# A change to a kernel

A Trainium2 kernel in raw Bass for eight cores. Each change is traced through the code before it is run; then its result is given, and at the end why.

## The inputs

From the reference program:

~~~python
kernel_name = 'mk_macaron_d2_jaxref_r8_d034b1'
~~~

The reference program's inputs, by name, type and shape, before any split over the cores:

~~~text
L0_attn_x: float32 [8, 256, 128]
L0_attn_Wqkv: float32 [384, 128]
L0_attn_Wproj: float32 [128, 128]
L0_attn_bproj: float32 [128]
L0_ffn_norm_g: float32 [128]
L0_ffn_norm_b: float32 [128]
L0_ffn_slot_g: float32 [128]
L0_ffn_slot_b: float32 [128]
L0_ffn_scale: float32 [1]
L0_ffn_slot_embeds: float32 [16, 64, 128]
L0_ffn_Wg: float32 [16, 128, 256]
L0_ffn_bg: float32 [16, 256]
L0_ffn_Wu: float32 [16, 128, 256]
L0_ffn_bu: float32 [16, 256]
L0_ffn_Wd: float32 [16, 256, 128]
L0_ffn_bd: float32 [16, 128]
L1_attn_Wq: float32 [128, 128]
L1_attn_Wk: float32 [128, 128]
L1_attn_Wv: float32 [128, 128]
L1_attn_Wo: float32 [128, 128]
L1_attn_bo: float32 [128]
L1_attn_proj: float32 [16, 32, 8]
L1_ffn_w1_w: float32 [512, 128]
L1_ffn_w1_s: float32 [512]
L1_ffn_w2_w: float32 [512, 128]
L1_ffn_w2_s: float32 [512]
L1_ffn_h1_w: float32 [512, 512]
L1_ffn_h1_s: float32 [512]
L1_ffn_h2_w: float32 [512, 512]
L1_ffn_h2_s: float32 [512]
L1_ffn_w3_w: float32 [128, 512]
L1_ffn_w3_s: float32 [128]
~~~

## The kernel

This version passes the check below. Parts that the changes do not touch are left out, as marked.

~~~python
from contextlib import ExitStack
import concourse.bass as bass
import concourse.mybir as mybir
import numpy as np
ALU = mybir.AluOpType
ACT = mybir.ActivationFunctionType
F32 = mybir.dt.float32
F32R = mybir.dt.float32r
BF16 = mybir.dt.bfloat16
I32 = mybir.dt.int32
U16 = mybir.dt.uint16
AX_X = mybir.AxisListType.X
AX_XY = mybir.AxisListType.XY
P = 128
CORES, SEQ, D = 8, 256, 128
PER = SEQ // P
EXPERTS, SLOTS, FE = 16, 64, 256
NSLOT = EXPERTS * SLOTS
ST = NSLOT // P
BANKS_L = ST // 2
EW = 3 * FE
W_BIAS, W_DOWN, PAIR = 2 * EW, 2 * EW + 2 * FE, 2 * EW + 2 * FE + D
HEADS, HD = 16, 8
FEAT = 32
HF = HEADS * FEAT
FG = HF // P
HG = HEADS // FG
QK_BANKS = ((0, 6), (1, 3))
NORM_BANK = (3, 2, 3, 3)
PHI_BANK = ((0, 1), (4, 5))
VA = HG * HD + HG
HID = 512
HK = HID // P
W12, H1 = 2 * HID, 2 * HID + HK * HID
H2 = H1 + HK * HID
FFW = H2 + HK * D
LOW = H2 // ST
LN_EPS = 1e-5
ATT_EPS = 1e-6
QK_SCALE = HD ** -0.5
MIXTURE_TILES = 13056
SLOT_BANK = ((2, 6), (3, 7))
DISP_BANK = (4, 5, 6, 4)
SUM_BANK = (7, 5, 7, 5)
ROWS_BY = ("PPAA", "VVAA")
TOKENS = PER * D
CHECKS_LA = 2
CHECKS_M1 = (0, 1, 2, 3, 4, 5)
CHECKED = 6
LEAD = 4
WARM = {"start": 14, "tokens": 6, "rows": 4, "slots": 2, "m0": 10, "la_kv": 2, "la_sums": 3, "la": 0, "m1": 10, "f0": 4, "fa_sums": 3, "fa": 8}
STAGES = ("m0", "la", "m1", "f0", "fa", "f1")
BEFORE = dict(zip(STAGES, ("ld",) + STAGES[:-1]))
LN_TOTALS = dict(moments=2 * PER, var=PER, rstd=PER, centred=PER, z0=1, z1=1, zturned=PER)
MOE_TOTALS = dict(
    zt0=1, zt1=1, affine=1, z_full=1, logits=BANKS_L, max_s=BANKS_L, exp=ST, rz=1, disp_turned=BANKS_L,
    disp_a=BANKS_L // 2, disp_b=BANKS_L // 2, slots=BANKS_L, slots_t=BANKS_L, max_part=PER, max_turned=1, negmax_n=1, shifted=BANKS_L,
    comb=BANKS_L, gate_up=ST, biased=ST, gelu=ST, hmid=ST, hturned=ST, hmid_t=ST, down=ST, eout=ST, combined=PER, zcol=PER)
FFN_TOTALS = dict(
    zhi=PER, zlo=PER, gate=HK, up=HK, silu=HK, mixed=HK, hidden0=HK, hidden1=HK, whole1=HK, whole2=HK, last=PER,
    **{f"{part}{layer}": HK for part in ("hi", "lo") for layer in range(2)})
TOTALS = {"m1": MOE_TOTALS, "f1": FFN_TOTALS}
EARLY = {}
LATE = {}
def columns(table, parts):
    at = 0
    for name, width in parts:
        table[name] = slice(at, at + width)
        at += width
    return at
N_EARLY = columns(EARLY, (("ident", P), ("norm_g", 1), ("norm_b", 1), ("slot_g", 1), ("slot_b", 1), ("scale", 1)))
N_LATE = columns(LATE, (("wqkv", 3 * D), ("wproj", D), ("headmask", D), ("bproj", D), ("bo", D), ("fw", 4 * D),
                        ("wqk_rows", 2 * D), ("proj_bd", HF), ("featmask", VA), ("ffn_s", 4 * HK), ("w3_s", D), ("headcols", HEADS)))
def as32(ap):
    return ap.bitcast(F32)
def build(nc, ins, out):
    with ExitStack() as ctx:
        def sb(name, shape, dtype=F32, scope=ctx):
            return scope.enter_context(nc.sbuf_tensor(name, shape, dtype))
        sems = {}
        def sem(name):
            stage, _, what = name.partition("_")
            if stage in STAGES and what in LN_TOTALS:
                name = f"ln_{what}"
            elif stage in ("m0", "m1", "f0", "f1") and what != "x":
                name = f"{stage[0]}_{what}"
            if name not in sems:
                sems[name] = ctx.enter_context(nc.semaphore(name))
            return sems[name]
        def earlier(name):
            stage, _, what = name.partition("_")
            if stage in STAGES and what in LN_TOTALS:
                return sum(LN_TOTALS[what] for before in STAGES[:STAGES.index(stage)] if what != "centred" or before not in ("m0", "fa"))
            return TOTALS[stage][what] if stage in TOTALS and what != "x" else 0
        def reached(name, value):
            return sem(name), value + earlier(name)
        class Steps:
            def __init__(self, name):
                self.sem, self.n = sem(name), earlier(name)
            def step(self):
                self.n += 1
                return self.sem, 1
        first = sb("first", [P, TOKENS + N_EARLY])
        x = first[:, 0:TOKENS].rearrange("p (i d) -> p i d", i=PER)
# ... lines 105 to 120 left out
        ffw = sb("ffw", [P, FFW])
# ... lines 122 to 134 left out
        gate_up = sb("gate_up", [P, LEAD, 2 * FE], F32, moe)
# ... lines 136 to 144 left out
        gate = sb("gate", [P, 2, FE], F32, moe)
# ... lines 146 to 172 left out
        fa_o = sb("fa_o", [P, PER, D], F32, fav)
        fa_ot = sb("fa_ot", [P, SEQ], F32, fav)
        fav.close()
        beyond = ExitStack()
        sb("mixture_tiles", [P, MIXTURE_TILES], F32, beyond)
        experts = ExitStack()
        wx = sb("wx", [P, ST, PAIR], F32, experts)
        experts.close()
        ffn = ExitStack()
        fz_hi = sb("fz_hi", [P, SEQ], F32R, ffn)
        fz_lo = sb("fz_lo", [P, SEQ], F32R, ffn)
        silu_out = sb("silu_out", [P, HK, SEQ], F32, ffn)
        act_whole = sb("act_whole", [P, 3, HK, SEQ], F32, ffn)
        act_hi = sb("act_hi", [P, 2, HK, SEQ], F32R, ffn)
        act_lo = sb("act_lo", [P, 2, HK, SEQ], F32R, ffn)
        ffn.close()
        beyond.close()
        ps = ctx.enter_context(nc.psum_tensor("ps", [P, 8, 512], F32))
        block = ctx.enter_context(nc.Block())
        def half(i):
            return slice(i * P, i * P + P)
        def lt(name):
            return late[:, LATE[name]]
        def early_col(name):
            return early[:, EARLY[name]]
        slot_rows = disp[:].rearrange("p k i n -> p (k i n)")[:, 0:NSLOT].rearrange("p (t d) -> p t d", t=ST)
        SH = ST // 2
        def rows_of(h, engine):
            return [h * SH + j for j in range(SH) if ROWS_BY[h][j] == engine]
        @block.sync
        def _(sp):
            for h in range(2):
                sp.dma_start(slot_rows[:, h * SH:h * SH + SH, :].rearrange("p t d -> p (t d)"), ins["slot_embeds"][h])\
                    .then_inc(sem(f"ld_slots{h}"), 16)
            for t in range(ST):
                sp.dma_start(wx[:, t, :], ins["wx"][t]).then_inc(sem(f"ld_pair{t}"), 16)
                if t == 0:
                    sp.dma_start(norm_rows[:], ins["norm_rows"]).then_inc(sem("ld_rows"), 16)
            sp.dma_start(late[:], ins["late"]).then_inc(sem("ld_late"), 16)
            sp.dma_start(ffw[:], ins["ffw"]).then_inc(sem("ld_ffw"), 16)
            view = out.rearrange("(t p) d -> p t d", p=P)
            sp.wait_ge(sem("f1_x"), 1)
            sp.dma_start(view[:, 0, :], x[:, 0, :]).then_inc(sem("stored"), 16)
            sp.wait_ge(sem("stored"), 16 * PER)
        @block.gpsimd
        def _(pool):
            def reciprocal_deviation(st):
                pool.wait_ge(*reached(f"{st}_var", PER))
                pool.tensor_tensor(rstd[st][:], var[st][:], half_power[:, 0:PER], ALU.pow).then_inc(sem(f"{st}_rstd"), PER)
            def affine_rows(st):
                gain, bias = (norm_rows[:, k * D:k * D + D].unsqueeze(1).broadcast_to([P, PER, D]) for k in range(2))
                if st == "m0":
                    pool.wait_ge(sem("ld_rows"), 16)
                    pool.wait_ge(sem("slot_normV1"), 2)
                for i in range(PER):
                    pool.wait_ge(*reached(f"{st}_z{i}", 1))
                pool.tensor_tensor(z_gained[:], z[st][:], gain, ALU.mult).then_inc(sem(f"{st}_affine"), 1)
                pool.wait_ge(*reached(f"{st}_affine", 1))
                pool.tensor_tensor(z_full[:], z_gained[:], bias, ALU.add).then_inc(sem(f"{st}_z_full"), 1)
            def with_bias(st, k, name):
                pool.wait_ge(sem(f"{BEFORE[st]}_x"), PER)
                if k == 0:
                    pool.wait_ge(sem("ld_late"), 16)
                pool.tensor_tensor(x_bias[:, k], x[:], lt(name).unsqueeze(1).broadcast_to([P, PER, D]), ALU.add)\
                    .then_inc(sem(f"{st}_xbias"), 1)
            pool.memset(half_power[:], -0.5).then_inc(sem("pool_const"), 1)
# ... lines 239 to 242 left out
            def slot_deviation(h):
                pool.wait_ge(sem("slot_var"), h + 1)
                cut = slice(h * SH, h * SH + SH)
                pool.tensor_tensor(slot_r[:, 1, cut], slot_r[:, 0, cut], half_power[:, 0:SH], ALU.pow).then_inc(sem("slot_rstd"), 1)
            def slot_norms(h):
                pool.wait_ge(sem("slot_shift"), h + 1)
                for t in rows_of(h, "P"):
                    pool.tensor_scalar(slot_rows[:, t, :], slot_rows[:, t, :], slot_r[:, 1, t:t + 1], slot_stat[:, t, 0:1], ALU.mult, ALU.add)\
                        .then_inc(sem(f"slot_normP{h}"), 1)
# ... lines 252 to 256 left out
            pool.wait_ge(sem("ld_late"), 16)
            pool.dma_start(ffw_hi[:], ins["ffw"][:, 0:H2]).then_inc(sem("ffw_hi"), 16)
            reciprocal_deviation("la")
            for i in range(PER):
# ... lines 261 to 269 left out
        def _(pe):
            def turn(dst, src):
                return pe.transpose(dst, src, ident)
            def keep_clock(bank, n):
                for _ in range(n):
                    pe.matmul(ps[:, bank, :], zeros[:, 0:P], zeros[:], start=True, stop=True, skip_group_check=True)
            def turn_tokens(st, banks):
                for i in range(PER):
                    pe.wait_ge(*reached(f"{st}_z{i}", 1))
                    turn(ps[:, banks[i], 0:P], z[st][:, i, :])\
                        .then_inc(sem(f"{st}_zturned"), 1)
            def turn_slot_rows(h):
                for j in range(SH):
                    who = ROWS_BY[h][j]
                    pe.wait_ge(sem(f"slot_norm{who}{h}"), ROWS_BY[h][:j + 1].count(who))
                    mm = turn(ps[:, SLOT_BANK[h][j // 2], half(j % 2)], slot_rows[:, h * SH + j, :])
                    if j % 2:
                        mm.then_inc(sem("slot_turned"), 1)
            def moe_tensor(st):
# ... lines 289 to 303 left out
                for k in range(BANKS_L):
                    if st == "m0":
                        if k == 2:
                            keep_clock(7, WARM["slots"])
                            turn_slot_rows(1)
                        pe.wait_ge(sem("slot_tV" if k % 2 else "slot_tA"), k // 2 + 1)
                    if st == "m1" and k == 3:
                        pe.wait_ge(sem("qk_feat"), 2)
# ... lines 312 to 316 left out
                def dispatch_ready(k):
                    pe.wait_ge(*reached(f"{st}_disp_b" if k < 2 else f"{st}_disp_a", k % 2 + 1))
                def turn_dispatch(k):
                    pe.wait_ge(*reached(f"{st}_exp", 2 * k + 2))
                    if k == 3:
                        dispatch_ready(0)
                    for i in range(PER):
                        for h in range(2):
                            mm = turn(ps[:, DISP_BANK[k], i * SEQ + h * P:i * SEQ + h * P + P], disp_t[:, 2 * k + h, half(i)])
                    mm.then_inc(sem(f"{st}_disp_turned"), 1)
                def slots(k):
                    dispatch_ready(k)
                    if k == 0:
                        pe.wait_ge(*reached(f"{st}_z_full", 1))
                    if k >= 2:
                        pe.wait_ge(*reached(f"{st}_slots_t", k - 1))
                    for i in range(PER):
                        mm = pe.matmul(ps[:, SUM_BANK[k], 0:2 * P], z_full[:, i, :], disp[:, k, i, :], start=i == 0, stop=i == PER - 1)
                    mm.then_inc(sem(f"{st}_slots"), 1)
# ... lines 336 to 357 left out
                def gate_and_up(t):
                    pe.wait_ge(*reached(f"{st}_slots_t", BANKS_L if t == 1 else t // 2 + 1))
                    if t >= 2:
                        pe.wait_ge(*reached(f"{st}_biased", t - 1))
                    if st == "m0":
                        pe.wait_ge(sem(f"ld_pair{t}"), 16)
                    for e in range(2):
                        mm = pe.matmul(ps[e * SLOTS:e * SLOTS + SLOTS, 4 + t % 2, :], slots_t[:, t * P + e * SLOTS:t * P + e * SLOTS + SLOTS],
                                       wx[:, t, e * EW:e * EW + 2 * FE], start=True, stop=True)
                    mm.then_inc(sem(f"{st}_gate_up"), 1)
                def turn_hidden(t):
                    pe.wait_ge(*reached(f"{st}_hmid", t + 1))
                    if t < 2:
                        pe.wait_ge(*reached(f"{st}_comb", t + 1))
                    else:
                        pe.wait_ge(*reached(f"{st}_hmid_t", t - 1))
                    for f in range(2):
                        mm = turn(ps[:, t % 2, half(f)], hmid[:, t % 2, half(f)])
                    mm.then_inc(sem(f"{st}_hturned"), 1)
# ... lines 377 to 418 left out
            def linear_attention_tensor(st):
# ... lines 420 to 422 left out
                for i in range(PER):
                    pe.wait_ge(sem(f"{st}_zt"), i + 1)
                    pe.matmul(ps[:, 2 + i, 0:D], la_zt[:, half(i)], wqkv[:, D:2 * D], start=True, stop=True).then_inc(sem(f"{st}_keys"), 1)
                pe.matmul(ps[:, 1, 0:SEQ], wqkv[:, 0:D], la_zt[:], start=True, stop=True).then_inc(sem(f"{st}_queries"), 1)
                for i in range(PER):
                    mm = pe.matmul(ps[:, 7, half(i)], la_zt[:, half(i)], wqkv[:, 2 * D:3 * D], start=True, stop=True)
                mm.then_inc(sem(f"{st}_values"), 1)
                pe.wait_ge(sem("den_rows"), 3)
                for i in range(PER):
                    pe.matmul(ps[:, 4 + i, 0:D + HEADS], den_rows[:, 0:P], den_rows[:, P:], start=True, stop=False, skip_group_check=True)
                pe.wait_ge(sem(f"{st}_v"), 1)
                pe.wait_ge(sem("la_ones"), 1)
# ... lines 435 to 439 left out
                pe.wait_ge(sem(f"{st}_qfeat"), 1)
                pe.wait_ge(sem(f"{st}_kv"), 2)
                for i in range(PER):
                    pe.matmul(ps[:, 4 + i, 0:D + HEADS], la_feat[:, 1, half(i)], la_kv[:], start=False, stop=True, skip_group_check=True)\
                        .then_inc(sem(f"{st}_sums"), 1)
                keep_clock(0, WARM["la_sums"])
                for i in range(PER):
                    pe.wait_ge(sem(f"{st}_o"), i + 1)
                    turn(ps[:, 2 + i, 0:P], la_o[:, i, :]).then_inc(sem(f"{st}_oturned"), 1)
                for i in range(PER):
                    pe.wait_ge(sem(f"{st}_ot"), i + 1)
                    pe.matmul(ps[:, 7 * i, 0:D], la_ot[:, half(i)], lt("wproj"), start=True, stop=True).then_inc(sem(f"{st}_projected"), 1)
                for k, bank in QK_BANKS:
                    pe.matmul(ps[:, bank, :], lt("wqk_rows")[:, k * D:k * D + D], lt("proj_bd"), start=True, stop=True).then_inc(sem("qk_feat_ps"), 1)
                keep_clock(1, WARM[st])
            def ffn_tensor(st):
                def network(exact):
                    w = ffw_hi if exact else ffw
                    view = (lambda ap: ap) if exact else as32
                    turn_tokens(st, (6, 7))
                    pe.wait_ge(*reached(f"{st}_zhi", PER))
                    for o in range(HK):
                        for bank, block in ((o, o), (4 + o, HK + o)):
                            pe.matmul(ps[:, bank, 0:SEQ], w[:, half(block)], view(fz_hi[:]), start=True, stop=False, skip_group_check=True)
                        pe.wait_ge(*reached(f"{st}_zlo", PER))
                        for bank, block, name in ((o, o, "gate"), (4 + o, HK + o, "up")):
                            pe.matmul(ps[:, bank, 0:SEQ], w[:, half(block)], view(fz_lo[:]), start=False, stop=True, skip_group_check=True)\
                                .then_inc(sem(f"{st}_{name}"), 1)
                    for layer in range(2):
                        def product(k, part, o):
                            at = (W12, H1)[layer] + k * HID + o * P
                            return pe.matmul(ps[:, 4 * layer + o, 0:SEQ], w[:, at:at + P], view(part[:, layer, k, :]),
                                             start=k == 0 and part is act_hi, stop=k == HK - 1 and part is act_lo, skip_group_check=True)
                        first = ((0, "hi"), (0, "lo"), (1, "hi")) if layer == 0 else ((0, "hi"), (1, "hi"), (0, "lo"))
                        for k, name in first + ((1, "lo"), (2, "hi"), (2, "lo")):
                            pe.wait_ge(*reached(f"{st}_{name}{layer}", k + 1))
                            for o in range(HK):
                                if (k, name) == (0, "hi"):
                                    pe.wait_ge(*reached(f"{st}_silu" if layer == 0 else f"{st}_mixed", o + 1))
                                product(k, act_hi if name == "hi" else act_lo, o)
                        pe.wait_ge(*reached(f"{st}_hi{layer}", HK))
                        pe.wait_ge(*reached(f"{st}_lo{layer}", HK))
                        for o in range(HK):
                            product(HK - 1, act_hi, o)
                            product(HK - 1, act_lo, o).then_inc(sem(f"{st}_hidden{layer}"), 1)
                if st == "f0":
                    pe.wait_ge(sem("inexact"), 1)
                    pe.wait_ge(sem("ffw_hi"), 16)
                any_low = pe.value_load(inexact[:], min_val=0, max_val=1)
                with pe.If(any_low != 0):
                    network(False)
                with pe.If(any_low == 0):
                    network(True)
                if st == "f0":
                    pe.wait_ge(sem("w3_scaled"), 1)
                for k in range(HK):
                    pe.wait_ge(*reached(f"{st}_whole2", k + 1))
                    for i in range(PER):
                        mm = pe.matmul(ps[:, i, 0:D], act_whole[:, 2, k, half(i)], ffw[:, H2 + k * D:H2 + k * D + D], start=k == 0, stop=k == HK - 1)
                        if k == HK - 1:
                            mm.then_inc(sem(f"{st}_last"), 1)
                if st != "f1":
                    keep_clock(2, WARM[st])
            def favor_tensor(st):
                fw = lt("fw")
                def transposed(k, tokens, bank):
                    pe.matmul(ps[:, bank, tokens], fw[:, k * D:k * D + D], fa_zt[:, tokens], start=True, stop=True).then_inc(sem(f"{st}_qk"), 1)
                def features(a):
                    pe.matmul(ps[:, 4 + a, :], fa_zt[:, half(a % 2)], qk_feat[:, a // 2, :], start=True, stop=True).then_inc(sem(f"{st}_xw"), 1)
                def norms(k, tiles):
                    for i in tiles:
                        for r in range(2):
                            at = i * P + r * 64
                            mm = pe.matmul(ps[r * 64:r * 64 + 64, NORM_BANK[2 * k + i], i * HEADS:i * HEADS + HEADS], fa_sq[:, k, at:at + 64],
                                           lt("headcols"), start=True, stop=True)
                    mm.then_inc(sem(f"{st}_norms"), 1)
                turn_tokens(st, (6, 7))
                pe.wait_ge(sem(f"{st}_zt"), 1)
                transposed(0, half(0), 0)
                features(0)
# ... lines 520 to 526 left out
                for i in range(PER):
                    mm = pe.matmul(ps[:, 1, half(i)], fa_zt[:, half(i)], fw[:, 2 * D:3 * D], start=True, stop=True)
                mm.then_inc(sem(f"{st}_vrows"), 1)
                norms(0, (1,))
# ... lines 531 to 539 left out
                for i in range(PER):
                    pe.matmul(ps[:, 2, 0:FG * VA], fa_eps[:], va[:, i, :], start=i == 0, stop=False, skip_group_check=True)
                for i in range(PER):
                    pe.wait_ge(sem(f"{st}_exp"), i + 1)
                    for g in range(FG):
                        for r in range(2):
                            at = g * P + r * 64
                            mm = pe.matmul(ps[r * 64:r * 64 + 64, 2, g * VA:g * VA + VA], fa_phi[:, i, at:at + 64],
                                           fa_v[:, i, g, :], start=False, stop=i == PER - 1, skip_group_check=True)
# ... lines 549 to 556 left out
                for i in range(PER):
                    for side in range(2):
                        pe.wait_ge(sem(f"{st}_phit{side}"), i + 1)
                    for g in range(FG):
                        for r in range(2):
# ... lines 562 to 568 left out
                for i in range(PER):
                    pe.wait_ge(sem(f"{st}_ot"), i + 1)
                    pe.matmul(ps[:, 4 + i, 0:D], fa_ot[:, half(i)], fw[:, 3 * D:4 * D], start=True, stop=True).then_inc(sem(f"{st}_projected"), 1)
                keep_clock(3, WARM[st])
            for st in STAGES:
                {"m": moe_tensor, "l": linear_attention_tensor, "f": ffn_tensor}[st[0]](st) if st != "fa" else favor_tensor(st)
        @block.scalar
        def _(act):
            def second_scaled(st):
                act.wait_ge(*reached(f"{st}_centred", PER))
                act.wait_ge(*reached(f"{st}_rstd", PER))
                act.mul(z[st][:, 1, :], z[st][:, 1, :], rstd[st][:, 1:2]).then_inc(sem(f"{st}_z1"), 1)
            ffw_low = ffw[:, 0:H2].bitcast(U16).rearrange("p (c h) -> p c h", h=2)[:, :, 0]
            def low_halves(u):
                if u > 0:
                    act.wait_ge(sem("inexact_sum"), u)
                act.activation(differs[:], ffw_low[:, u * LOW:u * LOW + LOW], ACT.Copy, accum_out=inexact_sum[:, u:u + 1])\
                    .then_inc(sem("inexact_sum"), 1)
            def moe_scalar(st):
                def exponentials(k):
                    act.wait_ge(*reached(f"{st}_max_s", k + 1))
                    for h in range(2):
                        t = 2 * k + h
                        act.activation(disp_t[:, t, :], ps[:, k, h * SEQ:h * SEQ + SEQ], ACT.Exp, bias=negmax_s[:, t:t + 1],
                                       accum_out=zsum_s[:, t:t + 1]).then_inc(sem(f"{st}_exp"), 1)
                def dispatch(k):
                    act.wait_ge(*reached(f"{st}_disp_turned", k + 1))
                    act.copy(disp[:, k].rearrange("p i n -> p (i n)"), ps[:, DISP_BANK[k], :]).then_inc(sem(f"{st}_disp_a"), 1)
                def slots_out(k):
                    act.wait_ge(*reached(f"{st}_slots", k + 1))
                    act.copy(slots_t[:, 2 * k * P:2 * k * P + 2 * P], ps[:, SUM_BANK[k], 0:2 * P]).then_inc(sem(f"{st}_slots_t"), 1)
                def combine_weights(k):
                    act.wait_ge(*reached(f"{st}_shifted", k + 1))
                    act.activation(comb[:, 2 * k:2 * k + 2, :].rearrange("p t n -> p (t n)"), ps[:, k, :], ACT.Exp).then_inc(sem(f"{st}_comb"), 1)
# ... lines 603 to 607 left out
                def slot_norms(h):
                    act.wait_ge(sem("slot_shift"), h + 1)
                    for t in rows_of(h, "A"):
                        act.activation(slot_rows[:, t, :], slot_rows[:, t, :], ACT.Identity, bias=slot_stat[:, t, 0:1], scale=slot_r[:, 1, t:t + 1])\
                            .then_inc(sem(f"slot_normA{h}"), 1)
                def slots_turned_out(h):
                    act.wait_ge(sem("slot_turned"), 2 * h + 1)
                    act.activation(slot_t[:, h * 512:h * 512 + 2 * P], ps[:, SLOT_BANK[h][0], 0:2 * P], ACT.Identity,
                                   bias=slot_col[:, 1:2], scale=slot_col[:, 0:1]).then_inc(sem("slot_tA"), 1)
                def tokens_out(i):
                    act.wait_ge(*reached(f"{st}_zturned", i + 1))
                    act.activation(zt[:, half(i)], ps[:, 4 + i, 0:P], ACT.Identity, bias=early_col("norm_b"), scale=early_col("norm_g"))\
                        .then_inc(sem(f"{st}_zt{i}"), 1)
# ... lines 621 to 641 left out
                def gelu(t):
                    act.wait_ge(*reached(f"{st}_biased", t + 1))
                    if t >= 2:
                        act.wait_ge(*reached(f"{st}_hmid", t - 1))
                    act.activation(gate[:, t % 2, :], gate_up[:, t % LEAD, 0:FE], ACT.Gelu).then_inc(sem(f"{st}_gelu"), 1)
                gelu(0)
                for t in range(ST):
# ... lines 649 to 653 left out
                    act.copy(hmid_t[:, t % 2, :], ps[:, t % 2, 0:FE]).then_inc(sem(f"{st}_hmid_t"), 1)
                    if st == "m1" and t in CHECKS_M1:
                        low_halves(CHECKS_LA + CHECKS_M1.index(t))
                if st == "m1":
                    act.preload_act_table(ACT.Silu)
                else:
                    act.preload_act_table(ACT.Exp)
            def linear_attention_scalar(st):
# ... lines 662 to 667 left out
                    act.activation(la_exp[:, 0, half(i)], ps[:, 2 + i, 0:D], ACT.Exp).then_inc(sem(f"{st}_kexp"), 1)
                act.wait_ge(sem(f"{st}_queries"), 1)
                act.activation(la_exp[:, 1, :], ps[:, 1, 0:SEQ], ACT.Exp).then_inc(sem(f"{st}_qexp"), 1)
                act.wait_ge(sem(f"{st}_values"), 1)
                act.copy(la_v[:, :, 0:D], ps[:, 7, 0:SEQ].rearrange("p (i c) -> p i c", i=PER)).then_inc(sem(f"{st}_v"), 1)
                for i in range(PER):
                    act.wait_ge(sem(f"{st}_oturned"), i + 1)
                    act.copy(la_ot[:, half(i)], ps[:, 2 + i, 0:P]).then_inc(sem(f"{st}_ot"), 1)
                act.wait_ge(sem("ld_ffw"), 16)
                for u in range(CHECKS_LA):
                    low_halves(u)
                for k, bank in QK_BANKS:
                    act.wait_ge(sem("qk_feat_ps"), k + 1)
                    act.mul(qk_feat[:, k, :], ps[:, bank, :], QK_SCALE).then_inc(sem("qk_feat"), 1)
            def ffn_scalar(st):
                second_scaled(st)
                for i in range(PER):
                    act.wait_ge(*reached(f"{st}_zturned", i + 1))
                    act.copy(fz_hi[:, half(i)], ps[:, 6 + i, 0:P]).then_inc(sem(f"{st}_zhi"), 1)
                scales = lt("ffn_s")
                def silu(o):
                    act.wait_ge(*reached(f"{st}_gate", o + 1))
                    act.activation(silu_out[:, o, :], ps[:, o, 0:SEQ], ACT.Silu, scale=scales[:, o:o + 1]).then_inc(sem(f"{st}_silu"), 1)
                def rounded(o):
                    act.wait_ge(*reached(f"{st}_mixed", o + 1))
                    act.copy(act_hi[:, 0, o, :], act_whole[:, 0, o, :]).then_inc(sem(f"{st}_hi0"), 1)
                for o in range(HK - 1):
                    silu(o)
                rounded(0)
                silu(HK - 1)
                for o in range(1, HK):
                    rounded(o)
                act.preload_act_table(ACT.Gelu)
                for layer in range(2):
                    for o in range(HK):
                        act.wait_ge(*reached(f"{st}_hidden{layer}", o + 1))
                        scale = scales[:, (2 + layer) * HK + o:(2 + layer) * HK + o + 1]
                        if layer == 0:
                            act.activation(act_hi[:, 1, o, :], ps[:, o, 0:SEQ], ACT.Gelu, scale=scale).then_inc(sem(f"{st}_hi1"), 1)
                        act.activation(act_whole[:, layer + 1, o, :], ps[:, 4 * layer + o, 0:SEQ], ACT.Gelu, scale=scale)\
                            .then_inc(sem(f"{st}_whole{layer + 1}"), 1)
                if st == "f0":
                    act.preload_act_table(ACT.Exp)
            def favor_scalar(st):
                for i in range(PER):
                    act.wait_ge(*reached(f"{st}_zturned", i + 1))
                    act.copy(fa_zt[:, half(i)], ps[:, 6 + i, 0:P]).then_inc(sem(f"{st}_zt"), 1)
                for n, (k, tokens, bank) in enumerate(((0, half(0), 0), (0, half(1), 1), (1, slice(0, SEQ), 0))):
                    act.wait_ge(sem(f"{st}_qk"), n + 1)
                    act.activation(fa_sq[:, k, tokens], ps[:, bank, tokens], ACT.Square, scale=QK_SCALE * 0.5 ** 0.5).then_inc(sem(f"{st}_sq"), 1)
                def exponentials(tiles):
                    for a in tiles:
                        act.wait_ge(sem(f"{st}_sub"), a + 1)
                        act.activation(fa_phi[:, a, :], fa_phi[:, a, :], ACT.Exp, scale=rstd[st][:, a % PER:a % PER + 1]).then_inc(sem(f"{st}_exp"), 1)
                for i in range(PER):
                    act.wait_ge(*reached(f"{st}_rstd", i + 1))
                exponentials((0,))
                act.wait_ge(sem(f"{st}_vrows"), 1)
                for i in range(PER):
                    act.mul(fa_v[:, i, :, 0:HG * HD], ps[:, 1, half(i)].rearrange("p (g d) -> p g d", g=FG), rstd[st][:, i:i + 1])\
                        .then_inc(sem(f"{st}_v"), 1)
                exponentials((1,))
                exponentials(range(PER, 2 * PER))
                for i in range(PER):
                    act.wait_ge(sem(f"{st}_phi_turned"), 2 * i + 1)
                    act.activation(fa_phit[:, i, 0:FG // 2].rearrange("p g n -> p (g n)"), ps[:, PHI_BANK[i][0], 0:2 * P], ACT.Identity, bias=fa_eps[:, 0:1])\
                        .then_inc(sem(f"{st}_phit0"), 1)
                act.preload_act_table(ACT.Silu)
                for i in range(PER):
                    act.wait_ge(sem(f"{st}_oturned"), i + 1)
                    act.copy(fa_ot[:, half(i)], ps[:, i, 0:P]).then_inc(sem(f"{st}_ot"), 1)
            for st in STAGES:
                {"m": moe_scalar, "l": linear_attention_scalar, "f": ffn_scalar}[st[0]](st) if st != "fa" else favor_scalar(st)
            act.wait_ge(sem("f1_x"), PER)
            act.dma_start(out.rearrange("(t p) d -> p t d", p=P)[:, 1, :], x[:, 1, :]).then_inc(sem("stored"), 16)
        @block.vector
        def _(dve):
            def normalise(st):
                go = Steps(f"{st}_moments")
                for i in range(PER):
                    dve.wait_ge(sem(f"{BEFORE[st]}_x"), i + 1)
                    dve.bn_stats(bn[st][:, i, :], x[:, i, :]).then_inc(*go.step())
                for i in range(PER):
                    dve.wait_ge(go.sem, go.n - PER + 1)
                    dve.bn_aggr(mom[st][:, i, :], bn[st][:, i, :]).then_inc(*go.step())
                dve.wait_ge(go.sem, go.n)
                a, b = (1.0 + LN_EPS, LN_EPS * LN_EPS) if st[0] == "m" else (1.0, LN_EPS)
                dve.tensor_scalar(var[st][:], mom[st][:, :, 1], a, b, ALU.mult, ALU.add).then_inc(sem(f"{st}_var"), PER)
                for i in range(PER):
                    dve.tensor_scalar(z[st][:, i, :], x[:, i, :], mom[st][:, i, 0:1], None, ALU.subtract).then_inc(sem(f"{st}_centred"), 1)
            def first_scaled(st):
                dve.wait_ge(*reached(f"{st}_centred", 1))
                dve.wait_ge(*reached(f"{st}_rstd", PER))
                dve.tensor_scalar(z[st][:, 0, :], z[st][:, 0, :], rstd[st][:, 0:1], None, ALU.mult).then_inc(sem(f"{st}_z0"), 1)
            def features_centred(st):
                go = Steps(f"{st}_moments")
                for i in range(PER):
                    dve.wait_ge(sem(f"{BEFORE[st]}_x"), i + 1)
                    dve.bn_stats(bn[st][:, i, :], x[:, i, :]).then_inc(*go.step())
                    dve.wait_ge(go.sem, go.n)
                    dve.bn_aggr(mom[st][:, i, :], bn[st][:, i, :]).then_inc(*go.step())
                    dve.wait_ge(go.sem, go.n)
                    dve.tensor_scalar(z[st][:, i, :], x[:, i, :], mom[st][:, i, 0:1], None, ALU.subtract).then_inc(sem(f"{st}_z{i}"), 1)
                dve.tensor_scalar(var[st][:], mom[st][:, :, 1], LN_EPS, None, ALU.add).then_inc(sem(f"{st}_var"), PER)
            def first_moments():
                go = Steps("m0_moments")
                dve.wait_ge(sem("ld_first"), 16)
                for i in range(PER):
                    dve.bn_stats(bn["m0"][:, i, :], x[:, i, :]).then_inc(*go.step())
                for i in range(PER):
                    dve.wait_ge(go.sem, i + 1)
                    dve.bn_aggr(mom["m0"][:, i, :], bn["m0"][:, i, :]).then_inc(*go.step())
                dve.wait_ge(go.sem, go.n)
                dve.tensor_scalar(var["m0"][:], mom["m0"][:, :, 1], 1.0 + LN_EPS, LN_EPS * LN_EPS, ALU.mult, ALU.add).then_inc(sem("m0_var"), PER)
            def slot_statistics(h):
                dve.wait_ge(sem(f"ld_slots{h}"), 16)
                for t in range(h * SH, h * SH + SH):
                    dve.bn_stats(slot_stat[:, t, 2:8], slot_rows[:, t, :]).then_inc(sem(f"slot_steps{h}"), 1)
            def slot_moments(h):
                for t in range(h * SH, h * SH + SH):
                    dve.wait_ge(sem(f"slot_steps{h}"), t - h * SH + 1)
                    dve.bn_aggr(slot_stat[:, t, 0:2], slot_stat[:, t, 2:8]).then_inc(sem(f"slot_steps{h}"), 1)
                dve.wait_ge(sem(f"slot_steps{h}"), 2 * SH)
                cut = slice(h * SH, h * SH + SH)
                dve.tensor_scalar(slot_r[:, 0, cut], slot_stat[:, cut, 1], LN_EPS, None, ALU.add).then_inc(sem("slot_var"), 1)
            def slots_turned_out(h):
                dve.wait_ge(sem("slot_turned"), 2 * h + 2)
                dve.wait_ge(sem("slot_col"), 2)
                dve.tensor_scalar(slot_t[:, h * 512 + 2 * P:h * 512 + 512], ps[:, SLOT_BANK[h][1], 0:2 * P], slot_col[:, 0:1], slot_col[:, 1:2],
                                  ALU.mult, ALU.add).then_inc(sem("slot_tV"), 1)
            def token_out(st, i):
                dve.wait_ge(*reached(f"{st}_zturned", i + 1))
                dve.tensor_scalar(zt[:, half(i)], ps[:, 4 + i, 0:P], early_col("norm_g"), early_col("norm_b"), ALU.mult, ALU.add)\
                    .then_inc(sem(f"{st}_zt{i}"), 1)
            def logit_maximum(st, k):
                dve.wait_ge(*reached(f"{st}_logits", k + 1))
                dve.tensor_reduce(negmax_s[:, 2 * k:2 * k + 2], ps[:, k, :].rearrange("p (t n) -> p t n", t=2), AX_X, ALU.max, negate=True)\
                    .then_inc(sem(f"{st}_max_s"), 1)
            def slot_norms(h):
                dve.wait_ge(sem("slot_shift"), h + 1)
                for t in rows_of(h, "V"):
                    dve.tensor_scalar(slot_rows[:, t, :], slot_rows[:, t, :], slot_r[:, 1, t:t + 1], slot_stat[:, t, 0:1], ALU.mult, ALU.add)\
                        .then_inc(sem(f"slot_normV{h}"), 1)
            def slot_shift(h):
                dve.wait_ge(sem("slot_rstd"), h + 1)
                cut = slice(h * SH, h * SH + SH)
                dve.scalar_tensor_tensor(slot_stat[:, cut, 0], slot_stat[:, cut, 0], -1.0, slot_r[:, 1, cut], ALU.mult, ALU.mult)\
                    .then_inc(sem("slot_shift"), 1)
            def slot_columns():
                dve.wait_ge(sem("ld_first"), 16)
                for k, name in enumerate(("slot_g", "slot_b")):
                    dve.tensor_tensor(slot_col[:, k:k + 1], early_col(name), early_col("scale"), ALU.mult).then_inc(sem("slot_col"), 1)
            def moe_vector(st):
                if st == "m0":
# ... lines 822 to 859 left out
                def biased(t):
                    if t == 0:
                        dve.wait_ge(*reached(f"{st}_rz", 1))
                    dve.wait_ge(*reached(f"{st}_gate_up", t + 1))
                    if t >= LEAD:
                        dve.wait_ge(*reached(f"{st}_hmid", t - LEAD + 1))
                    dve.scalar_tensor_tensor(gate_up[:, t % LEAD, :], ps[:, 4 + t % 2, :], rz_s[:, t:t + 1], wx[:, t, W_BIAS:W_DOWN], ALU.mult, ALU.add)\
                        .then_inc(sem(f"{st}_biased"), 1)
                def mix(t):
                    dve.wait_ge(*reached(f"{st}_gelu", t + 1))
                    if t >= 2:
                        dve.wait_ge(*reached(f"{st}_hturned", t - 1))
                    dve.tensor_tensor(hmid[:, t % 2, :], gate_up[:, t % LEAD, FE:2 * FE], gate[:, t % 2, :], ALU.mult).then_inc(sem(f"{st}_hmid"), 1)
                def experts_out(t):
                    dve.wait_ge(*reached(f"{st}_down", t + 1))
                    dve.tensor_tensor(eout[:, t, 0:D], ps[:, 2 + t % 2, 0:D], wx[:, t, W_DOWN:PAIR], ALU.add).then_inc(sem(f"{st}_eout"), 1)
                for t in range(LEAD - 2):
                    biased(t)
# ... lines 878 to 899 left out
                for i in range(PER):
                    dve.wait_ge(*reached(f"{st}_zcol", i + 1))
                    dve.scalar_tensor_tensor(x[:, i, :], ps[:, 6 + i, 0:D], zcol[:, i:i + 1], x[:, i, :], ALU.mult, ALU.add).then_inc(sem(f"{st}_x"), 1)
            def linear_attention_vector(st):
                def key_features(i):
                    dve.wait_ge(sem(f"{st}_kexp"), i + 1)
                    dve.tensor_scalar(la_min[:, 0, half(i)], la_exp[:, 0, half(i)], 1.0, None, ALU.min).then_inc(sem(f"{st}_kmin"), 1)
                    dve.wait_ge(sem(f"{st}_kmin"), i + 1)
                    dve.scalar_tensor_tensor(la_feat[:, 0, half(i)], ps[:, 2 + i, 0:D], 0.0, la_min[:, 0, half(i)], ALU.max, ALU.add)\
                        .then_inc(sem(f"{st}_kfeat"), 1)
                normalise(st)
# ... lines 911 to 916 left out
                dve.wait_ge(sem(f"{st}_qmin"), 1)
                dve.scalar_tensor_tensor(la_feat[:, 1, :], ps[:, 1, 0:SEQ], 0.0, la_min[:, 1, :], ALU.max, ALU.add).then_inc(sem(f"{st}_qfeat"), 1)
                dve.wait_ge(sem("ld_late"), 16)
                dve.wait_ge(sem(f"{st}_kv_sums"), 1)
# ... lines 921 to 925 left out
                for i in range(PER):
                    dve.wait_ge(sem(f"{st}_divide"), i + 1)
                    dve.tensor_tensor(la_o[:, i, :].rearrange("p (h d) -> p h d", d=HD), ps[:, 4 + i, 0:D].rearrange("p (h d) -> p h d", d=HD),
                                      la_den[:, i, :].unsqueeze(2).broadcast_to([P, HEADS, HD]), ALU.mult).then_inc(sem(f"{st}_o"), 1)
                dve.wait_ge(sem(f"{st}_xbias"), 1)
                for i in range(PER):
                    dve.wait_ge(sem(f"{st}_projected"), i + 1)
                    dve.tensor_tensor(x[:, i, :], ps[:, 7 * i, 0:D], x_bias[:, 0, i, :], ALU.add).then_inc(sem(f"{st}_x"), 1)
            def ffn_vector(st):
                def low(layer, o, ready):
                    dve.wait_ge(*reached(f"{st}_hi{layer}", o + 1))
                    dve.wait_ge(*reached(f"{st}_{ready}", o + 1))
                    dve.tensor_tensor(act_lo[:, layer, o, :], act_whole[:, layer, o, :], as32(act_hi[:, layer, o, :]), ALU.subtract)\
                        .then_inc(sem(f"{st}_lo{layer}"), 1)
                normalise(st)
                first_scaled(st)
                for i in range(PER):
                    dve.wait_ge(*reached(f"{st}_zhi", i + 1))
                    dve.tensor_tensor(fz_lo[:, half(i)], ps[:, 6 + i, 0:P], as32(fz_hi[:, half(i)]), ALU.subtract).then_inc(sem(f"{st}_zlo"), 1)
                scales = lt("ffn_s")
                for o in range(HK):
                    dve.wait_ge(*reached(f"{st}_up", o + 1))
                    dve.wait_ge(*reached(f"{st}_silu", o + 1))
                    dve.scalar_tensor_tensor(act_whole[:, 0, o, :], ps[:, 4 + o, 0:SEQ], scales[:, HK + o:HK + o + 1], silu_out[:, o, :],
                                             ALU.mult, ALU.mult).then_inc(sem(f"{st}_mixed"), 1)
                    if o >= 1:
                        low(0, o - 1, "mixed")
                low(0, HK - 1, "mixed")
                if st == "f0":
                    w3 = ffw[:, H2:].rearrange("p (k d) -> p k d", k=HK)
                    dve.tensor_scalar(w3_half[:], lt("w3_s"), 0.5, None, ALU.mult).then_inc(sem("w3_half"), 1)
                    dve.wait_ge(sem("w3_half"), 1)
                    dve.wait_ge(sem("ld_ffw"), 16)
                    dve.tensor_tensor(w3, w3, w3_half[:].unsqueeze(1).broadcast_to([P, HK, D]), ALU.mult).then_inc(sem("w3_scaled"), 1)
                for o in range(HK):
                    low(1, o, "whole1")
                for i in range(PER):
                    dve.wait_ge(*reached(f"{st}_last", i + 1))
                    dve.tensor_tensor(x[:, i, :], ps[:, i, 0:D], x[:, i, :], ALU.add).then_inc(sem(f"{st}_x"), 1)
            def favor_vector(st):
                def by_head(ap):
                    return ap.rearrange("p (h m) -> p h m", m=FEAT)
                def maximum(a):
                    dve.wait_ge(sem(f"{st}_xw"), a + 1)
                    dve.tensor_reduce(fa_max[:, a, :], by_head(ps[:, 4 + a, :]), AX_X, ALU.max).then_inc(sem(f"{st}_max"), 1)
                def shift(a):
                    i = a % PER
                    dve.wait_ge(sem(f"{st}_max"), a + 1)
                    dve.wait_ge(sem(f"{st}_norms"), min(a + 1, 3))
                    dve.wait_ge(*reached(f"{st}_rstd", i + 1))
                    dve.scalar_tensor_tensor(fa_shift[:, a, :], ps[:, NORM_BANK[a], i * HEADS:i * HEADS + HEADS], rstd[st][:, i:i + 1],
                                             fa_max[:, a, :], ALU.mult, ALU.add).then_inc(sem(f"{st}_shift"), 1)
                def subtract(a):
                    dve.wait_ge(sem(f"{st}_shift"), a + 1)
                    dve.tensor_tensor(by_head(fa_phi[:, a, :]), by_head(ps[:, 4 + a, :]),
                                      fa_shift[:, a, :].unsqueeze(2).broadcast_to([P, HEADS, FEAT]), ALU.subtract).then_inc(sem(f"{st}_sub"), 1)
                features_centred(st)
                dve.memset(fa_v[:, :, :, HG * HD:], 1.0).then_inc(sem("fa_const"), 1)
                dve.memset(fa_eps[:], ATT_EPS).then_inc(sem("fa_const"), 1)
                for tiles in ((0,), (1,), (2, 3)):
                    for step in (maximum, shift, subtract):
                        for a in tiles:
                            step(a)
                dve.wait_ge(sem(f"{st}_kv_sums"), 1)
                dve.tensor_tensor(fa_kv[:], ps[:, 2, 0:FG * VA].rearrange("p (g v) -> p g v", g=FG), lt("featmask").unsqueeze(1).broadcast_to([P, FG, VA]),
                                  ALU.mult).then_inc(sem(f"{st}_kv"), 1)
                go = Steps(f"{st}_divide")
                sums = [ps[:, 6 + i, 0:FG * VA].rearrange("p (g v) -> p g v", g=FG) for i in range(PER)]
                den = [fa_den[:, i, :].rearrange("p (g h) -> p g h", g=FG) for i in range(PER)]
                for i in range(PER):
                    dve.wait_ge(sem(f"{st}_phi_turned"), 2 * i + 2)
                    dve.tensor_scalar(fa_phit[:, i, FG // 2:].rearrange("p g n -> p (g n)"), ps[:, PHI_BANK[i][1], 0:2 * P], ATT_EPS, None, ALU.add)\
                        .then_inc(sem(f"{st}_phit1"), 1)
                for i in range(PER):
                    dve.wait_ge(sem(f"{st}_sums"), i + 1)
                    dve.tensor_scalar(den[i], sums[i][:, :, HG * HD:], ATT_EPS * FEAT, None, ALU.add).then_inc(*go.step())
                    dve.wait_ge(go.sem, go.n)
                    dve.reciprocal(fa_den[:, i, :], fa_den[:, i, :]).then_inc(*go.step())
                    dve.wait_ge(go.sem, go.n)
                    dve.tensor_tensor(fa_o[:, i, :].rearrange("p (g h d) -> p g h d", g=FG, h=HG),
                                      sums[i][:, :, 0:HG * HD].rearrange("p g (h d) -> p g h d", h=HG),
                                      den[i].unsqueeze(3).broadcast_to([P, FG, HG, HD]), ALU.mult).then_inc(sem(f"{st}_o"), 1)
                dve.wait_ge(sem(f"{st}_xbias"), 1)
                for i in range(PER):
                    dve.wait_ge(sem(f"{st}_projected"), i + 1)
                    dve.tensor_tensor(x[:, i, :], ps[:, 4 + i, 0:D], x_bias[:, 1, i, :], ALU.add).then_inc(sem(f"{st}_x"), 1)
            for st in STAGES:
                {"m": moe_vector, "l": linear_attention_vector, "f": ffn_vector}[st[0]](st) if st != "fa" else favor_vector(st)
# ... lines 1014 to 1048 left out
def kernel(**inputs):
# ... lines 1050 to 1057 left out
    ins = {k[3:]: nc.dram_tensor(k, v.shape, F32, kind="ExternalInput").ap() for k, v in maps[0].items()}
    out = nc.dram_tensor("out_0", (SEQ, D), F32, kind="ExternalOutput").ap()
# ... lines 1060 to 1063 left out
~~~

## The check

Each version is built for the chip and then run in the instruction-level simulator with its race detector on. The run must end, and the outputs must be finite and agree with the reference within bounds. A version can fail by a data race, a semaphore race, a deadlock, NaN or inf, wrong values, a read of memory that it has not written, or a refusal by the build. The simulator fills memory that was never written with NaN and refuses most reads of bytes that still belong to an earlier tile.

## Change 1, to the kernel above

~~~diff
--- before.py
+++ after.py
@@ -191,6 +191,8 @@
         block = ctx.enter_context(nc.Block())
         def half(i):
             return slice(i * P, i * P + P)
+        def hidden(layer, o):
+            return ps[:, 4 * layer + o, SEQ * (1 - layer):SEQ * (2 - layer)]
         def lt(name):
             return late[:, LATE[name]]
         def early_col(name):
@@ -458,24 +460,26 @@
                     view = (lambda ap: ap) if exact else as32
                     turn_tokens(st, (6, 7))
                     pe.wait_ge(*reached(f"{st}_zhi", PER))
-                    for o in range(HK):
-                        for bank, block in ((o, o), (4 + o, HK + o)):
-                            pe.matmul(ps[:, bank, 0:SEQ], w[:, half(block)], view(fz_hi[:]), start=True, stop=False, skip_group_check=True)
+                    for pair in range(HK // 2):
+                        for o in (2 * pair, 2 * pair + 1):
+                            for bank, block in ((o, o), (4 + o, HK + o)):
+                                pe.matmul(ps[:, bank, 0:SEQ], w[:, half(block)], view(fz_hi[:]), start=True, stop=False, skip_group_check=True)
                         pe.wait_ge(*reached(f"{st}_zlo", PER))
-                        for bank, block, name in ((o, o, "gate"), (4 + o, HK + o, "up")):
-                            pe.matmul(ps[:, bank, 0:SEQ], w[:, half(block)], view(fz_lo[:]), start=False, stop=True, skip_group_check=True)\
-                                .then_inc(sem(f"{st}_{name}"), 1)
+                        for o in (2 * pair, 2 * pair + 1):
+                            for bank, block, name in ((o, o, "gate"), (4 + o, HK + o, "up")):
+                                pe.matmul(ps[:, bank, 0:SEQ], w[:, half(block)], view(fz_lo[:]), start=False, stop=True, skip_group_check=True)\
+                                    .then_inc(sem(f"{st}_{name}"), 1)
                     for layer in range(2):
                         def product(k, part, o):
                             at = (W12, H1)[layer] + k * HID + o * P
-                            return pe.matmul(ps[:, 4 * layer + o, 0:SEQ], w[:, at:at + P], view(part[:, layer, k, :]),
+                            return pe.matmul(hidden(layer, o), w[:, at:at + P], view(part[:, layer, k, :]),
                                              start=k == 0 and part is act_hi, stop=k == HK - 1 and part is act_lo, skip_group_check=True)
                         first = ((0, "hi"), (0, "lo"), (1, "hi")) if layer == 0 else ((0, "hi"), (1, "hi"), (0, "lo"))
                         for k, name in first + ((1, "lo"), (2, "hi"), (2, "lo")):
                             pe.wait_ge(*reached(f"{st}_{name}{layer}", k + 1))
                             for o in range(HK):
-                                if (k, name) == (0, "hi"):
-                                    pe.wait_ge(*reached(f"{st}_silu" if layer == 0 else f"{st}_mixed", o + 1))
+                                if (k, name) == (0, "hi") and layer == 1:
+                                    pe.wait_ge(*reached(f"{st}_mixed", o + 1))
                                 product(k, act_hi if name == "hi" else act_lo, o)
                         pe.wait_ge(*reached(f"{st}_hi{layer}", HK))
                         pe.wait_ge(*reached(f"{st}_lo{layer}", HK))
@@ -691,20 +695,19 @@
                 def rounded(o):
                     act.wait_ge(*reached(f"{st}_mixed", o + 1))
                     act.copy(act_hi[:, 0, o, :], act_whole[:, 0, o, :]).then_inc(sem(f"{st}_hi0"), 1)
-                for o in range(HK - 1):
+                silu(0)
+                for o in range(1, HK):
                     silu(o)
-                rounded(0)
-                silu(HK - 1)
-                for o in range(1, HK):
-                    rounded(o)
+                    rounded(o - 1)
+                rounded(HK - 1)
                 act.preload_act_table(ACT.Gelu)
                 for layer in range(2):
                     for o in range(HK):
                         act.wait_ge(*reached(f"{st}_hidden{layer}", o + 1))
                         scale = scales[:, (2 + layer) * HK + o:(2 + layer) * HK + o + 1]
                         if layer == 0:
-                            act.activation(act_hi[:, 1, o, :], ps[:, o, 0:SEQ], ACT.Gelu, scale=scale).then_inc(sem(f"{st}_hi1"), 1)
-                        act.activation(act_whole[:, layer + 1, o, :], ps[:, 4 * layer + o, 0:SEQ], ACT.Gelu, scale=scale)\
+                            act.activation(act_hi[:, 1, o, :], hidden(0, o), ACT.Gelu, scale=scale).then_inc(sem(f"{st}_hi1"), 1)
+                        act.activation(act_whole[:, layer + 1, o, :], hidden(layer, o), ACT.Gelu, scale=scale)\
                             .then_inc(sem(f"{st}_whole{layer + 1}"), 1)
                 if st == "f0":
                     act.preload_act_table(ACT.Exp)
~~~

### Trace

1. The hunks in order.
 - Hunk 1 adds `hidden(layer, o)`. Layer 0 gives `ps[:, o, 256:512]` and layer 1 gives `ps[:, 4 + o, 0:256]`.
 - Hunk 2a regroups the gate/up matmuls in pairs of `o`. It touches banks 0-7, columns 0:256, and semaphores zlo, gate and up.
 - Hunk 2b sends the layer-0 products to `hidden(0, o)` and drops the PE wait on `silu` for layer 0.
 - Hunk 3a reorders `silu` and `rounded` on the scalar queue.
 - Hunk 3b makes the Gelu activations read `hidden(...)`.

2. Addresses in `hidden`. With SEQ = 256, layer 0 is `256*1 : 256*2`, that is columns 256:512 of banks 0-3. Layer 1 is `0:256` of banks 4-7, as before. Each is 256 fp32 = 1 KiB, inside one 2 KiB bank. The writer `product` and both readers, `act_hi[:, 1, o, :]` and `act_whole[:, layer + 1, o, :]`, use the same function. The shapes match, with 256 columns on each side.

3. Pair loop. HK = 4, so pair is 0 and 1. Pair 0 writes the hi terms to banks 0, 4, 1, 5, then waits for zlo, then adds the lo terms there. Pair 1 writes banks 2, 6, 3, 7. Question: can banks 6 and 7 be overwritten while the turned tokens there are still read? The scalar queue reads them for `fz_hi` and the vector queue for `fz_lo`. PE passed `zhi` >= PER and `zlo` >= PER before pair 1, so both readers are finished.
 Banks 1 and 5 are now written before the zlo wait. Their earlier readers lie before the previous stage's `x`. The new z1 needs `centred`, which follows the moments taken from that x, and `zhi` needs both z. For f1, for example, bank 5's `projected` is read by the vector instruction that produces `fa_x`. These writes are ordered.

4. Increment order in the pair loop: gate and up become 1, then 2, then 3, 4, in ascending `o`. `silu(o)` waits for gate >= o + 1, and the vector side waits for up >= o + 1. Counts and meaning hold. Within one bank, start=True precedes the lo accumulation, and no other group opens in that bank between them.

5. Scalar and vector queues: is there a cycle?
 - Scalar: silu0, silu1, rounded0, silu2, rounded1, silu3, rounded2, rounded3.
 - Vector: mixed0, mixed1, low0, mixed2, low1, mixed3, low2, low3.
 - rounded0 needs mixed >= 1, which needs silu >= 1: done.
 - low0 needs hi0 >= 1: rounded0 depends only on mixed0, earlier on the vector queue.
 - mixed2 needs silu >= 3, and silu2 follows rounded0: done.
 - Last trip: low3 needs hi0 >= 4, and rounded3 needs mixed >= 4, which precedes low3.

 No cycle is formed, and the totals stay at HK each.

6. The removed wait. The old line `pe.wait_ge(*reached(f"{st}_silu" if layer == 0 else f"{st}_mixed", o + 1))` guarded every bank of layer 0 before its first product. Now only `(k, name) == (0, "hi") and layer == 1` waits. For layer 0 the PE waits once for `hi0` >= 1 and then issues products for o = 0, 1, 2, 3 into banks 0, 1, 2, 3. What has the scalar queue finished at hi0 = 1? That increment belongs to rounded0, which stands after silu0 and silu1 in a strict FIFO. Banks 0 and 1 are therefore behind their gate reads.

7. Bank 2, middle trip. The scalar queue's next instruction after rounded0 is `act.activation(silu_out[:, o, :], ps[:, o, 0:SEQ], ACT.Silu, ...)` with o = 2; gate >= 3 was met long before. It reads bank 2, columns 0:256, all partitions. The PE, released by the same hi0 = 1, writes bank 2, columns 256:512, all partitions. The PE has no wait on silu >= 3, and silu2 has no wait on a layer-0 product. Nothing orders the pair.
 By the Trainium skill's ScalarE page an ACTIVATE of 256 elements costs about 400 ns, so it spans several matmul slots.

8. Bank 3, last trip. silu3 stands after rounded1. The PE writes bank 3 for (0, "hi") after hi0 >= 1, again for (0, "lo") after lo0 >= 1, and for (1, "hi") after hi0 >= 2, which is just when silu3 starts. None of these conditions includes silu3.

9. Do disjoint columns save it? As data, yes: no bytes are shared. start=True clears written-bits over the whole bank but leaves the gate data readable, and the gate accumulation is already complete. Yet the Trainium skill's PSUM page states that a TensorE write and a ScalarE read in one bank and quadrant collide even at disjoint columns, with no arbitration: the hardware raises PSUM_COLLISION and reads come back wrong. All four quadrants are shared here. In the new scalar order the removed wait is what would keep the bank single-user.

10. Remaining places. Layer-1 first products still wait for `mixed`, so the vector reads of the up banks are finished. The Gelu reads of bank o follow `hidden0` >= o + 1, after the last product there. The final products write banks 0 and 1 at columns 0:128 only after `whole2`, which follows every `whole1` read on the scalar queue. Stale contents of columns 256:512 are overwritten by start=True.

11. Weighing. Counts, addresses and queue order hold, so deadlock and wrong indexing are unlikely. The fault met first is in f0: PE layer-0 products in banks 2 and 3 beside silu2 and silu3, unordered and likely to overlap in time. The forecast is a PSUM bank conflict. The remaining doubt is whether the detector counts accesses to disjoint columns of one bank.

Verdict before the run: it fails with a data race (chance of passing: 17 in 100).

### Result

The version failed with a data race.

~~~text
PsumBankConflict: PSUM bank conflict (core 0): PE WRITE(ps) and the earlier Activation READ(ps) both use PSUM bank 2, partitions 0-31, and nothing orders them: the earlier instruction is Activation instruction #105 and engine PE is only synchronized with Activation instructions through #104.
Prior Instruction I-1465 : ACT Activation wait:S[f_gate]>=3 out=[dt.float32@silu_out_set+512:[[1024, 128], [1, 256]]] in=[dt.float32@ps_set+1024:[[4096, 128], [1, 256]], 0, dt.float32@late_set+2214:[[2372, 128], [1, 1]], 0] func=ActivationFunctionType.Silu  update:S[f_silu]++1
Current Instruction I-789 :  PE Matmult out=[dt.float32@ps_set+1280:[[4096, 128], [1, 256]]] in=[dt.float32r@act_hi_set:[[2048, 128], [1, 256]], dt.float32r@ffw_hi_set+1280:[[5120, 128], [1, 128]]] start_tensor_calc=True stop_tensor_calc=False tile_size=(128, 128) tile_position=(0, 0) 
~~~

## Trying a fix

Step 7 found this fault and step 8 its bank 3 twin. Activation #105 is `silu(2)`, reading bank 2 from +1024 after `f_gate` >= 3; #104 is `rounded(0)`; PE I-789 is the o = 2 product at +1280. This repair orders each layer-0 first product after its bank's `silu` read.

~~~diff
--- before.py
+++ after.py
@@ -479,6 +479,6 @@
                             pe.wait_ge(*reached(f"{st}_{name}{layer}", k + 1))
                             for o in range(HK):
-                                if (k, name) == (0, "hi") and layer == 1:
-                                    pe.wait_ge(*reached(f"{st}_mixed", o + 1))
+                                if (k, name) == (0, "hi"):
+                                    pe.wait_ge(*reached(f"{st}_silu" if layer == 0 else f"{st}_mixed", o + 1))
                                 product(k, act_hi if name == "hi" else act_lo, o)
                         pe.wait_ge(*reached(f"{st}_hi{layer}", HK))
~~~

The PE now reaches each of banks 0-3 for layer 0 only after that bank's Silu has finished, and its later products there follow in queue order. The new risk is a cycle: `silu(3)` stands behind `rounded(1)`, but that needs only `mixed` >= 2, fed by gate and up matmuls already issued, so none closes. No count changes. The upper half-bank and the paired gate loop are kept. A hidden second fault is the small doubt left. Chance of passing: 93 in 100.

The patched version passed the check.

The run confirms that the restored wait orders banks 2 and 3 and that no cycle forms; it was not run on a chip. The patch cures the fault. It gives up the early start of the layer-0 products on banks 2 and 3 beside `silu(2)` and `silu(3)`. The move to columns 256:512 stays in the code, but with the wait back it lets no product start before the Silu read of its bank. For banks 0 and 1 the wait adds no order, as `hi0` >= 1 already covers their reads. The paired loop was not tested alone.

## Why change 1 failed

The rule comes from the Trainium skill's PSUM page: a TensorE write and a ScalarE read in one bank and quadrant at the same time collide, disjoint columns included. By that page a chip is harmed too where the two overlap in time, with error 1004 and mostly wrong read data (not run). Before the change the per-bank `silu` wait protected these lines, since each first product of layer 0 waited for the Silu read of its own bank.

The trace in hindsight. The forecast was right and for the right cause; steps 6, 7 and 9 decided it and hold. One figure is off. Step 7 puts the ACTIVATE at "about 400 ns"; `silu` takes its scale from `scales[:, o:o + 1]`, a [128,1] pointer, so the ScalarE page gives 186 + 93 + 0.833*256, about 492 ns. The finding does not depend on it. The first result settles the doubt in step 11: the detector counts disjoint columns of one bank. Bank 3, step 8, is a second instance that the message does not name; the patched version orders it with the same wait. No deciding step rested on left-out lines.

To carry over. When a matmul output moves to other columns of a bank and a PE wait is dropped for it, list, for each bank, which reader the remaining semaphore count has passed; disjoint columns do not separate the accesses of two engines to one bank and quadrant.
